# A change to a kernel

A Trainium2 kernel in raw Bass. Each change is traced through the code before it is run; then its result is given, and at the end why.

## The inputs

The reference program's inputs, by name, type and shape:

~~~text
L0_attn_x: float32 [1, 2048, 512]
L0_attn_ln1_g: float32 [512]
L0_attn_ln1_b: float32 [512]
L0_attn_ln2_g: float32 [512]
L0_attn_ln2_b: float32 [512]
L0_attn_tm_g: float32 [512]
L0_attn_tm_b: float32 [512]
L0_attn_time_decay: float32 [512]
L0_attn_time_first: float32 [512]
L0_attn_Wk: float32 [512, 512]
L0_attn_Wv: float32 [512, 512]
L0_attn_Wr: float32 [512, 512]
L0_attn_Wo: float32 [512, 512]
L0_attn_bo: float32 [512]
L0_attn_cm_g: float32 [512]
L0_attn_cm_b: float32 [512]
L0_attn_Wck: float32 [512, 2048]
L0_attn_Wcv: float32 [2048, 512]
L0_attn_Wcr: float32 [512, 512]
L0_ffn_gate_w: float32 [512, 32]
L0_ffn_e_bias: float32 [32]
L0_ffn_Wu: float32 [32, 512, 256]
L0_ffn_Wd: float32 [32, 256, 512]
L0_ffn_Wsu: float32 [512, 1024]
L0_ffn_Wsd: float32 [1024, 512]
~~~

## The kernel

This version passes the check below. Parts that the changes do not touch are left out, as marked.

~~~python
import concourse.bass as bass
from concourse import mybir
from contextlib import ExitStack
F = mybir.dt.float32
R = mybir.dt.float32r
HALF = mybir.dt.float16
I32 = mybir.dt.int32
U32 = mybir.dt.uint32
ALU = mybir.AluOpType
ACT = mybir.ActivationFunctionType
AX = mybir.AxisListType.X
P = 128
T, H = 2048, 512
NT = T // P
BT = 4
NB = NT // BT
BLK = BT * P
C = H // P
# ... lines 19 to 22 left out
E, EI, TOPK, GROUPS = 32, 256, 4, 4
# ... lines 24 to 35 left out
    def __init__(self, engine, sem, base=0):
        self.engine, self.sem, self.base, self.k = engine, sem, base, 0
# ... lines 38 to 45 left out
    engine.nop(nofuse=True)
def program(nc, a, out, scratch):
    ctx = ExitStack()
    sem_names = {}
    def sem(name):
        if name not in sem_names:
            sem_names[name] = ctx.enter_context(nc.semaphore(name))
        return sem_names[name]
    def at(name, shape, dt, kb):
        return nc.alloc_sbuf_tensor_at(name, shape, dt, offset=SBUF0 + int(kb * KB))
    with ctx:
# ... lines 57 to 59 left out
        hT_d = scratch("hT_d", [NB, P, 2, C, BLK])
# ... lines 61 to 64 left out
        open_rows = shx_d[T - BLK:T].rearrange("(n p) (u d) -> p n u d", p=P, u=2)
        spare_rows = [m[T:T + 2 * P].rearrange("(n p) (u d) -> p n u d", p=P, u=2) for m in (res_d, shx_d)]
        ident = at("ident", [P, P], F, 200.5)
        onesq = at("onesq", [P, P], F, 201)
# ... lines 69 to 79 left out
        wck = [[at(f"wck_{s}{q}", [P, C, BLK], R, 32 * n + 8 * q) for q in range(4)] for n, s in enumerate(("hi", "lo"))]
# ... lines 81 to 86 left out
        pv = at("pv", [P, C, H], F, 16)
        tmp0 = at("tmp0", [P, BT, H], F, 24)
# ... lines 89 to 92 left out
        xs = at("xs", [P, C, BLK + 1], F, 186)
        mix = [[at(f"mix_{s}{n}", [P, C, BLK], R, kb) for s, kb in zip(("hi", "lo"), kbs)]
# ... lines 95 to 98 left out
        mx = [at(f"mx{n}", [P, C, BLK], F, kb) for n, kb in enumerate((144, 172.5))]
        raws = {name: at(f"raw_{name}", [P, C, H], F, kb) for name, kb in (
            ("wr", 164.5), ("wcr", 72), ("wcv0", 88), ("wcv1", 88), ("wcv2", 172.5), ("wcv3", 172.5),
            ("wck0", 32), ("wck1", 40), ("wck2", 48), ("wck3", 56))}
        vmb = at("vmb", [P, C, P], F, 160.5)
# ... lines 104 to 106 left out
        tm_g, tm_b, decay, tf_g, om_g, tf_b, dsum, dwb, vm = (at(name, [P, C], F, 184.5 + n / 32) for n, name in enumerate(
            ("tm_g", "tm_b", "decay", "tf_g", "om_g", "tf_b", "dsum", "dwb", "vm")))
# ... lines 109 to 115 left out
        f2 = at("f2", [P, BT, H], F, 120)
        hb = at("hb", [P, BT, H], F, 128)
        xcT = [at(f"xcT_{s}", [P, C, BLK + 1], R, 136 + 8.0625 * n) for n, s in enumerate(("hi", "lo"))]
        rc = at("rc", [P, BT, H], F, 152.5)
        ra = at("ra", [P, 2, BLK], F, 160.5)
        ksp = [at(f"ksp_{s}", [P, 2, BLK], R, 164.5 + 4 * n) for n, s in enumerate(("hi", "lo"))]
        hT = [at(f"hT_{c}", [P, 2, BLK], R, kb) for c, kb in enumerate((172.5, 176.5, 196, 186))]
        gw = [at(f"gw_{s}", [P, C, E], R, 180.5 + 0.5 * n) for n, s in enumerate(("hi", "lo"))]
        gwf = at("gwf", [P, C, E], F, 181.5)
        sgT = at("sgT", [E, BLK], F, 182)
# ... lines 126 to 128 left out
        hT3 = at("hT3", [P, 2, C, BLK], R, 96)
        wsd = [at(f"wsd_{s}", [P, NSI, H], R, 32 + 16 * n) for n, s in enumerate(("hi", "lo"))]
        hTb = at("hTb", [P, 2, 2, C, BLK], R, 64)
# ... lines 132 to 141 left out
        before = at("before", [P, GROUPS, GROUPS], F, 181.5)
# ... lines 143 to 169 left out
        bank = [ctx.enter_context(nc.psum_tensor(f"bank{i}", [P, 512], F)) for i in range(8)]
        block = ctx.enter_context(nc.Block())
        RSQRT_STEPS = 2 + 9
        def rsqrt_of(dve, st, v, y, half, magic, t):
            st.do(nc.vector.tensor_scalar(half, v.bitcast(I32), 1, None, ALU.logical_shift_right))
            st.sync()
            st.do(nc.vector.tensor_scalar(magic, half, -1.0, float(0x5F3759DF), ALU.mult, ALU.add))
            guess = magic.bitcast(F)
            for _ in range(3):
                st.sync()
                st.do(nc.vector.scalar_tensor_tensor(out=t, in0=guess, scalar=-0.5, in1=guess, op0=ALU.mult, op1=ALU.mult))
                st.sync()
                st.do(nc.vector.tensor_tensor(t, t, v, ALU.mult))
                st.sync()
                st.do(nc.vector.scalar_tensor_tensor(out=y, in0=t, scalar=1.5, in1=guess, op0=ALU.add, op1=ALU.mult))
# ... lines 185 to 189 left out
        def stats(dve, st, src, eps):
            for j in range(BT):
                st.do(nc.vector.bn_stats(bns[:, j], src[:, j]))
            st.sync(apart=True)
            for j in range(BT):
                st.do(nc.vector.bn_aggr(bna[:, j], bns[:, j]))
            st.sync()
            st.do(nc.vector.tensor_scalar(nsc[:, 1], bna[:, :, 1], eps, None, ALU.add))
            st.sync()
        SETS = ((0, 1), (2, 3, 4, 5), (6, 7, 8, 9), (10, 11, 12, 13), (14, 15))
# ... lines 200 to 205 stand in the diff
                  **{f"wcv{q}": wcv[q // 2] for q in range(4)}}
        SPLIT_ORDER = ("wr", "wcv0", "wck0", "wcr", "wcv1", "wcv2", "wck1", "wck2", "wck3", "wcv3")
        def split_count(name):
            return SPLIT_ORDER.index(name) + 1
        def raw_loaded(name):
            return ("wcv_raw", 16 * int(name[3]) + 16) if name.startswith("wcv") else (f"{name}_raw", 16)
        def act_hi(act, name):
            hi, lo = SPLITS[name]
            loaded, count = raw_loaded(name)
            act.wait_ge(sem(loaded), count)
            nc.scalar.activation(flat(hi), flat(raws[name]), ACT.Copy).then_inc(sem("whi"), 1)
        def dve_lo(dve, name):
            hi, lo = SPLITS[name]
            dve.wait_ge(sem("whi"), split_count(name))
            nc.vector.tensor_tensor(flat(lo), flat(raws[name]), flat(hi), ALU.subtract).then_inc(sem("wlo"), 1)
        def dve_params(dve, st):
            dve.wait_ge(sem("pt_in"), 16 * 4)
            st.do(nc.vector.tensor_tensor(tf_g[:], tf[:], tm_g[:], ALU.mult))
            st.do(nc.vector.tensor_tensor(tf_b[:], tf[:], tm_b[:], ALU.mult))
            st.sync()
# ... lines 226 to 232 stand in the diff
            n, m = len(cur), len(prev)
            v, y, t = (chain_f[:, k, 0:2 * n + m] for k in range(3))
            for k, tile in enumerate(prev):
                st.do(nc.vector.bn_stats(bns1[:, k], xt(tile)))
            for k, tile in enumerate(cur):
                if tile % 2 == 0:
                    dve.wait_ge(sem(f"part_in{tile // 2}"), 16)
                st.do(nc.vector.bn_stats(bns0[:, k], xt(tile)))
# ... lines 241 to 246 left out
            if cur:
                st.do(nc.vector.tensor_scalar(v[:, 0:n], bna0[:, 0:n, 1], EPS_OUT, None, ALU.add))
                st.do(nc.vector.tensor_scalar(v[:, n:2 * n], bna0[:, 0:n, 1], 1.0 + EPS_IN, EPS_OUT * EPS_IN,
                                              ALU.mult, ALU.add))
            if prev:
                st.do(nc.vector.tensor_scalar(v[:, 2 * n:], bna1[:, 0:m, 1], EPS_IN, None, ALU.add))
            st.sync()
            rsqrt_of(dve, st, v, y, chain_i[:, 0, 0:2 * n + m], chain_i[:, 1, 0:2 * n + m], t)
            if prev:
                first = prev[0]
                nc.vector.tensor_copy(r2[:, first:first + m], y[:, 2 * n:]).then_inc(sem("norm_in"), 1)
                nc.vector.scalar_tensor_tensor(out=nm2[:, first:first + m], in0=bna1[:, 0:m, 0], scalar=-1.0,
                                               in1=y[:, 2 * n:], op0=ALU.mult, op1=ALU.mult).then_inc(sem("norm_in"), 1)
            if middle:
                middle()
            if cur:
# ... lines 263 to 265 left out
                for k, tile in enumerate(cur):
                    st.do(nc.vector.scalar_tensor_tensor(out=xt(tile), in0=xt(tile), scalar=bna0[:, k, 0:1],
                                                         in1=g1b[:, 0], op0=ALU.subtract, op1=ALU.mult))
                st.do(nc.vector.tensor_copy(mean0[:, first:first + n], bna0[:, 0:n, 0]))
                st.do(nc.vector.tensor_copy(rstd0[:, first:first + n], y[:, 0:n]))
                st.sync()
                for k, tile in enumerate(cur):
                    st.do(nc.vector.scalar_tensor_tensor(out=xt(tile), in0=xt(tile), scalar=y[:, n + k:n + k + 1],
                                                         in1=g1b[:, 1], op0=ALU.mult, op1=ALU.add))
                st.sync()
        def dve_mix(dve, b):
            if b >= 2:
# ... lines 278 to 284 stand in the diff
                dve.wait_ge(sem("mix_in"), b * C + C)
                nc.vector.tensor_copy(xs[:, :, 0:1], xs[:, :, BLK:BLK + 1]).then_inc(sem("xs_free"), 1)
        def pool_mix_lo(pool, b):
            hi, lo = mix[b % 2]
            for c in range(C):
                pool.wait_ge(sem("mixhi_in"), b * C + c + 1)
                nc.gpsimd.tensor_tensor(lo[:, c], mx[b % 2][:, c], hi[:, c], ALU.subtract).then_inc(sem("mixlo_in"), 1)
        def stage1_vector(dve):
            st = Steps(dve, sem("s1_dve"))
            for g in range(4):
                dve_set(dve, st, g)
# ... lines 296 to 305 stand in the diff
            dve.wait_ge(sem("wv_in"), 16)
            for c in range(C):
                nc.vector.scalar_tensor_tensor(out=pv[:, c], in0=bank[c][:], scalar=tm_g[:, c:c + 1], in1=wv[:, c],
# ... lines 309 to 319 stand in the diff
            dve.wait_ge(sem("bob_in"), 16)
            nc.vector.tensor_tensor(sbc[:], bank[1][:], bob[:], ALU.add).then_inc(sem("sbc_in"), 1)
            dve.wait_ge(sem("sbc_in"), 1)
            return front
        def act_decay(act, t):
            if t >= 8:
                act.wait_ge(sem("m_done"), t - 7)
            nc.scalar.activation(dec[:, t % 8], tdb[:], ACT.Exp, scale=ages[:, t:t + 1]).then_inc(sem("dec_in"), 1)
        def act_norm(act, g):
            act.wait_ge(sem("norm_in"), 2 * g + 2)
            for t in SETS[g]:
                nc.scalar.activation(xt(t), xt(t), ACT.Identity, bias=nm2[:, t:t + 1],
                                     scale=r2[:, t:t + 1]).then_inc(sem("n1_in"), 1)
# ... lines 333 to 339 stand in the diff
            act.wait_ge(sem("mix_in"), b * C + c + 1)
            nc.scalar.activation(hi[:, c], mx[b % 2][:, c], ACT.Copy).then_inc(sem("mixhi_in"), 1)
        def act_turned(act, b):
            for c in range(C):
                act_shifted(act, b, c)
                if c:
                    act_mix_hi(act, b, c - 1)
            act_mix_hi(act, b, C - 1)
        def act_gate(act, b, j):
            t = b * BT + j
            act.wait_ge(sem("z_in"), t + 1)
            if b == 0:
                act.wait_ge(sem("pv_in"), C)
            if t >= BT + 2:
                act.wait_ge(sem(f"zo_st{t % 2}"), 16 * (t // 2) - 16 * BT // 2)
            nc.scalar.activation(f2[:, j] if b == 0 else zo[t % 2][:], bank[6 + t % 2][:],
                                 ACT.Sigmoid).then_inc(sem("z_free"), 1)
        def stage1_scalar(act):
# ... lines 358 to 367 left out
            for c in range(C):
                nc.scalar.activation(unused[:], ages_row[:], ACT.Exp, scale=decay[:, c:c + 1],
                                     accum_out=dsum[:, c:c + 1]).then_inc(sem("dsum_in"), 1)
                act.wait_ge(sem("dsum_in"), c + 1)
# ... lines 372 to 375 left out
            act_hi(act, "wcv0")
            for t in range(12, NT):
                act_decay(act, t)
            act_norm(act, 3)
            act_turned(act, 0)
            act_norm(act, 4)
            act_hi(act, "wck0")
            act_turned(act, 1)
# ... lines 384 to 412 stand in the diff
                           allow_small_or_imprecise_dtypes=True).then_inc(sem("ages_in"), 1)
            nc.gpsimd.iota(ages_row[:], [[1, T]], base=0, channel_multiplier=0,
                           allow_small_or_imprecise_dtypes=True).then_inc(sem("ages_in"), 1)
            nc.gpsimd.memset(ident[:], 0.0).then_inc(sem("cst"), 1)
            nc.gpsimd.memset(onesq[:], 1.0).then_inc(sem("cst"), 1)
            nc.gpsimd.memset(zrow[:], 0.0).then_inc(sem("cst"), 1)
            pool.wait_ge(sem("cst"), 3)
            nc.gpsimd.affine_select(out=ident[:], in_=ident[:], compare_op=ALU.not_equal, fill=1.0, base=0,
                                    pattern=[[-1, P]], channel_multiplier=1).then_inc(sem("cst"), 1)
            nc.gpsimd.affine_select(out=tri[:], in_=onesq[:], compare_op=ALU.is_gt, fill=0.0, base=0,
                                    pattern=[[1, P]], channel_multiplier=-1).then_inc(sem("cst"), 1)
            for b in range(NB):
                pool_mix_lo(pool, b)
        def pe_decayed(pe, *tiles):
            for t in tiles:
                pe.wait_ge(sem("n1_in"), t + 1)
                pe.wait_ge(sem("dec_in"), t + 1)
                for c in range(C):
                    i = nc.tensor.matmul(bank[c][:], xt(t)[:, c * P:(c + 1) * P], dec[:, t % 8], start=t == 0,
                                         stop=t == NT - 1)
# ... lines 433 to 442 stand in the diff
            hilo = mix[b % 2]
            for j in tiles:
                t = b * BT + j
# ... lines 446 to 451 stand in the diff
            pe.wait_ge(sem("wv_in"), 16)
            pe.wait_ge(sem("pt_in"), 16 * 4)
            for h in range(C):
                for c in range(C):
                    i = nc.tensor.matmul(bank[7][:, h:h + 1], wv[:, c, h * P:(h + 1) * P], tm_b[:, c:c + 1],
                                         start=c == 0, stop=c == C - 1)
            i.then_inc(sem("wb_in"), 1)
        def pe_vmix(pe):
# ... lines 460 to 468 stand in the diff
            for h in range(C):
                i = nc.tensor.matmul(bank[1][:], vmb[:, h], wo[:, h], start=h == 0, stop=h == C - 1)
            i.then_inc(sem("srow_in"), 1)
        def stage1_tensor(pe):
            pe_decayed(pe, 0, 1)
            pe_beta(pe)
            pe_decayed(pe, *range(2, 10))
            pe.wait_ge(sem("cst"), 5)
            pe_turn(pe, 0, 0, 1, 2, 3)
            pe_decayed(pe, *range(10, 14))
            pe_turn(pe, 1, 0, 1, 2, 3)
            pe_decayed(pe, 14, 15)
# ... lines 481 to 499 stand in the diff
                for k, (l, r) in enumerate(parts):
                    i = nc.tensor.matmul(dst, lhs(l, c), rhs(r, c), start=c == 0 and k == 0,
                                         stop=c == n - 1 and k == 2)
            return i
        def vec(name):
            return a[name].partition_broadcast(P)
        x_rows = a["L0_attn_x"][0].rearrange("(b j p) d -> b p j d", j=BT, p=P)
        wck_rows = a["L0_attn_Wck"].rearrange("(c p) (q n) -> q p c n", p=P, q=4)
# ... lines 508 to 511 left out
        def sp_raw(sp, name, rows):
            sp.dma_start(raws[name][:], rows).then_inc(sem(raw_loaded(name)[0]), 16)
        def sp_x(sp, n):
            sp.dma_start((f1_flat if n < 4 else xq[:])[:, 2 * (n % 4):2 * (n % 4) + 2], x_pairs[n]).then_inc(sem(f"part_in{n}"), 16)
        def sp_gate(sp, b, *tiles):
            for j in tiles:
                t = b * BT + j
                sp.wait_ge(sem("z_free"), t + 1)
                sp.dma_start(z_d[t * P:(t + 1) * P], zo[t % 2][:]).then_inc(sem(f"zo_st{t % 2}"), 16)
# ... lines 521 to 528 left out
        def stage1_sync(sp):
# ... lines 530 to 532 left out
            for name, credit in (("u_in", 4), ("h_st", 16), ("kc_free", 2), ("klo_in", 2), ("vc_done", 2),
                                 ("loTH_in", 8), ("ht_st", 16),
# ... lines 535 to 541 left out
            for tile, v in ((tm_g, "tm_g"), (tm_b, "tm_b"), (tf, "time_first"), (decay, "time_decay")):
# ... lines 543 to 554 left out
            sp.dma_start(gwf[:], square("L0_ffn_gate_w")).then_inc(sem("gwf_in"), 16)
            sp.wait_ge(sem("cst"), 5)
            for n in range(2):
                for u in range(2):
                    for rows in spare_rows:
                        sp.dma_start(rows[:, n, u], zrow[:].bitcast(F)).then_inc(sem("spare_st"), 16)
            sp.wait_ge(sem("tr_in"), 2 * C)
            for b in range(2):
                sp.dma_start(f1[:, b], x_rows[b]).then_inc(sem("x2_in"), 16)
            store_wcv(sp, 0)
            sp.wait_ge(sem("wst"), 32)
            sp_raw(sp, "wcv1", wcv_rows[1])
# ... lines 567 to 575 stand in the diff
        TH_AT = 3
        FRONT, TAIL = 4 * BT + 2 * (STATS_STEPS + RSQRT_STEPS) + 3 * BT, STATS_STEPS + RSQRT_STEPS
        def xx(b, j):
            return f1[:, bass.ds(b & 1, 1), j].rearrange("p a d -> p (a d)")
        def dve_front_x(dve, b, x0=tmp):
            st = Steps(dve, sem("front_dve"), b * FRONT - (0 if isinstance(b, int) and b == 0 else BT))
            wait_apart(dve, sem("x2_in"), 32 if isinstance(b, int) else 16 * b + 16)
            if not isinstance(b, int):
                wait_apart(dve, sem("ht_st"), 16 * C * (b - 1) + 16)
                wait_apart(dve, sem("lg_in"), b - 1)
            for j in range(BT):
                st.do(nc.vector.tensor_scalar(x0[:, j], xx(b, j), mean0[:, bass.ds(b * BT + j, 1)],
                                              rstd0[:, bass.ds(b * BT + j, 1)], ALU.subtract, ALU.mult))
            return st
        def dve_front(dve, b, st=None, x0=tmp, before=()):
            if st is None:
                st = dve_front_x(dve, b)
            opening = isinstance(b, int) and b == 0
            if not opening:
                wait_apart(dve, sem("zl_in"), 16 * b)
            for j in range(BT):
                if opening:
                    dve.wait_ge(sem("z_free"), j + 1)
                st.do(nc.vector.tensor_tensor(f2[:, j], f2[:, j], sbc[:], ALU.mult))
            st.sync()
            for j in range(BT):
                st.do(nc.vector.tensor_tensor(f2[:, j], f2[:, j], x0[:, j], ALU.add))
            st.sync()
            if not opening:
                for j in range(BT):
                    st.do(nc.vector.tensor_tensor(xx(b, j), xx(b, j), f2[:, j], ALU.add))
            to = tmp0 if opening else f2
            for n in (0, 2):
                src = f2 if n == 0 else to
# ... lines 610 to 613 left out
                for j in range(BT):
                    st.do(nc.vector.scalar_tensor_tensor(out=to[:, j], in0=src[:, j], scalar=bna[:, j, 0:1],
                                                         in1=g2b[:, n], op0=ALU.subtract, op1=ALU.mult))
                st.sync()
                for j in range(BT):
                    i = nc.vector.scalar_tensor_tensor(out=to[:, j], in0=to[:, j], scalar=nsc[:, 2, j:j + 1],
                                                       in1=g2b[:, n + 1], op0=ALU.mult, op1=ALU.add)
                    st.do(i) if n == 0 else i.then_inc(sem("xc_in"), 1)
                if n == 0:
# ... lines 623 to 632 stand in the diff
            dve.wait_ge(sem("h_st"), 16 * b + 16)
            for j in range(BT):
                nc.vector.tensor_tensor(hb[:, j], rc[:, j], bank[j][:], ALU.mult).then_inc(sem("u_in"), 1)
        def dve_tail_b(dve, b):
            st = Steps(dve, sem("tail_dve"), b * TAIL)
            dve.wait_ge(sem("u_in"), 4 + b * BT + BT)
            for j in range(BT):
                nc.vector.tensor_tensor(xx(b, j), xx(b, j), hb[:, j], ALU.add).then_inc(sem("xp_in"), 1)
            wait_apart(dve, sem("xp_in"), b * BT + BT)
            stats(dve, st, f1[:, bass.ds(b & 1, 1)].rearrange("p a j d -> p (a j) d"), EPS_OUT)
            rsqrt(dve, st, nsc[:, 1], nsc[:, 2])
            for j in range(BT):
                nc.vector.tensor_scalar(hb[:, j], xx(b, j), bna[:, j, 0:1], nsc[:, 2, j:j + 1],
                                        ALU.subtract, ALU.mult).then_inc(sem("h_in"), 1)
            dve.wait_ge(sem("h_in"), b * BT + BT)
            assert st.k == TAIL, (st.k, TAIL)
        def dve_lo_h(dve, b):
            for c in range(C):
                dve.wait_ge(sem("hiTH_in"), b * C + c + 1)
                nc.vector.tensor_tensor(hT[c][:, 1], bank[6 + c % 2][:], hT[c][:, 0],
                                        ALU.subtract).then_inc(sem("loTH_in"), 1)
        def stage2_vector(dve, front):
# ... lines 655 to 665 stand in the diff
                nc.vector.tensor_tensor(xx(0, j), xx(0, j), f2[:, j], ALU.add).then_inc(sem("sum0_in"), 1)
            dve.wait_ge(sem("sum0_in"), BT)
            for name in ("wcv2", "wck1", "wck2", "wck3"):
                dve_lo(dve, name)
            dve_front(dve, 1, before=(lambda: dve_lo(dve, "wcv3"), lambda: None))
            dve.wait_ge(sem("wst"), 32 * 4)
            with dve.Fori(1, NB - 1) as b:
                dve_lo_xc(dve, b)
                dve_tail_a(dve, b - 1)
# ... lines 675 to 677 left out
            dve_lo_xc(dve, NB - 1)
# ... lines 679 to 684 left out
            lo3(dve, nc.vector, ORDER3[3])
            dve_lo_h(dve, NB - 1)
        def act_hi_xc(act, b, first=False):
            act.wait_ge(sem("trT_in"), b * C + 1)
            if first:
                act.wait_ge(sem("carry2"), 2)
            else:
                for s in range(2):
                    nc.scalar.activation(xcT[s][:, :, 0:1], xcT[s][:, :, BLK:BLK + 1], ACT.Copy).then_inc(sem("carry2"), 1)
# ... lines 694 to 700 stand in the diff
                act.wait_ge(sem("rcp_in"), b * BT + j + 1)
                nc.scalar.activation(rc[:, j], bank[6 + j % 2][:], ACT.Sigmoid).then_inc(sem("rc_in"), 1)
        def act_inner(act, n, i, router=None, kc=4):
            act.wait_ge(sem("kc_in"), n + 1)
            act.wait_ge(sem("klo_in"), n + 1)
            nc.scalar.activation(ra[:, i % 2], bank[kc + i % 2][:], ACT.Relu).then_inc(sem("kc_free"), 1)
            act.wait_ge(sem("kc_free"), n + 3)
            nc.scalar.activation(ra[:, i % 2], ra[:, i % 2], ACT.Square).then_inc(sem("sq"), 1)
            if router is not None:
# ... lines 710 to 712 left out
            nc.scalar.activation(ksp[0][:, i % 2], ra[:, i % 2], ACT.Copy).then_inc(sem("khi_in"), 1)
        def act_hi_h(act, b, c):
            act.wait_ge(sem("trH_in"), b * C + c + 1)
            act.wait_ge(sem("ht_st"), 16 * C * b + 16)
            nc.scalar.activation(hT[c][:, 0], bank[6 + c % 2][:], ACT.Copy).then_inc(sem("hiTH_in"), 1)
# ... lines 718 to 722 left out
                act.wait_ge(sem("lg_in"), b + 1)
                nc.scalar.activation(sgT[:], bank[5][0:E], ACT.Sigmoid).then_inc(sem("sg_in"), 1)
        def act_router_behind(act, b, i):
            if i == TH_AT:
                act_hi_h(act, b, 2)
                act_hi_h(act, b, 3)
            if i == TH_AT + 2:
                wait_apart(act, sem("tsc_in"), b + 1)
                nc.scalar.activation(scores[:, bass.ds(b * BT, BT)].rearrange("p j e -> p (j e)"), bank[6][:, 0:BT * E],
# ... lines 732 to 738 stand in the diff
            for i in range(NCI):
                act_inner(act, b * NCI + i, i, None if first else b - 1)
                if first and i in EARLY:
                    act_hi(act, EARLY[i])
# ... lines 743 to 750 stand in the diff
                act_block2(act, b)
            act_block2(act, NB - 1, last=True)
        def pool_inner(pool, n, i):
            pool.wait_ge(sem("khi_in"), n + 1)
            nc.gpsimd.tensor_tensor(ksp[1][:, i % 2], ra[:, i % 2], ksp[0][:, i % 2],
                                    ALU.subtract).then_inc(sem("klo_in"), 1)
        def stage2_gpsimd(pool):
            with pool.Fori(0, NB) as b:
# ... lines 759 to 764 left out
        def pe_inner_down(pe, n, i, last, rhs, to=0):
            pe.wait_ge(sem("klo_in"), n + 3)
            for j in range(BT):
                for k, (l, r) in enumerate(((0, 0), (0, 1), (1, 0))):
                    m = nc.tensor.matmul(bank[to + j][:], ksp[l][:, i % 2, j * P:(j + 1) * P], rhs(r),
                                         start=i == 0 and k == 0, stop=i == last and k == 2)
                if to and i == last:
                    m.then_inc(sem("sum3"), 1)
            if not (to and i == last):
                m.then_inc(sem("vc_done"), 1)
        def pe_logits(pe, b, c):
            pe.wait_ge(sem("loTH_in"), 8 + b * C + c + 1)
            for k, (l, r) in enumerate(((0, 0), (0, 1), (1, 0))):
                m = nc.tensor.matmul(bank[5][0:E], gw[l][:, c], hT[c][:, r], start=c == 0 and k == 0,
# ... lines 779 to 781 left out
        def pe_turn_norm(pe, b, c):
            if c >= 2:
                pe.wait_ge(sem("loTH_in"), 8 + b * C + c - 1)
            for j in range(BT):
                m = nc.tensor.transpose(bank[6 + c % 2][:, j * P:(j + 1) * P], hb[:, j, c * P:(c + 1) * P], ident[:])
# ... lines 787 to 804 left out
                pe_turn_norm(pe, b, 2)
                pe_logits(pe, b, 1)
                pe_turn_norm(pe, b, 3)
            if router and i == TH_AT + 2:
                pe_scores(pe, b)
        def pe_scores(pe, b):
            wait_apart(pe, sem("sg_in"), b + 1)
            for j in range(BT):
# ... lines 813 to 832 stand in the diff
                if i == 0:
                    pe.wait_ge(sem("u_in"), b * BT + 4)
                pe.wait_ge(sem(f"vr_in{i % 4}"), 64 * b + 16 * (i // 4) + 16)
                pe_inner_down(pe, b * NCI + i, i, NCI - 1, lambda s: vring[:, i % 4, s * H:(s + 1) * H])
            def up(i):
                if first and i and i % 4 == 0:
                    pe.wait_ge(sem("wlo"), split_count(f"wck{i // 4}"))
                pe_inner_up(pe, b * NCI + i, i % 4, [m[i // 4] for m in wck], lambda s, c: xcT[s][:, c, 0:BLK])
            for i in range(NCI):
                pe_inner(pe, b - 1, i, b * NCI + i, up, down, not first, b * BT + BT)
            for i in (NCI - 2, NCI - 1):
                if not last:
                    c = 2 * (i - NCI + 2)
                    pe_turn_xc(pe, b + 1, c)
# ... lines 847 to 855 stand in the diff
            with pe.Fori(1, NB - 1) as b:
                pe_block2(pe, b)
            pe_block2(pe, NB - 1, last=True)
        hT_rows = hT_d.rearrange("b p s c t -> b c p s t")
        def sp_tail2(sp, b):
            wait_apart(sp, sem("xp_in"), b * BT + BT)
            sp.dma_start(xp_rows[bass.ds(b, 1)].rearrange("a p j d -> p (a j) d"),
                         f1[:, bass.ds(b & 1, 1)].rearrange("p a j d -> p (a j) d")).then_inc(sem("xp_st"), 16)
            wait_apart(sp, sem("h_in"), b * BT + BT)
            sp.dma_start(h_rows[bass.ds(b, 1)].rearrange("a p j d -> p (a j) d"), hb[:]).then_inc(sem("h_st"), 16)
        def sp_hT(sp, b):
            for c in range(C):
                wait_apart(sp, sem("loTH_in"), 8 + b * C + c + 1)
                sp.dma_start(hT_rows[bass.ds(b, 1), c].rearrange("a p s t -> p (a s) t"),
                             hT[c][:].bitcast(F)).then_inc(sem("ht_st"), 16)
        def sp_block2(sp, b, first=False, last=False):
# ... lines 872 to 878 left out
            if not last:
# ... lines 880 to 882 left out
                sp.dma_start(f2[:], z_rows[bass.ds(b + 1, 1)].rearrange("a p j d -> p (a j) d")).then_inc(sem("zl_in"), 16)
# ... lines 884 to 930 left out
        def pe_counts(pe):
# ... lines 932 to 934 left out
            nc.tensor.matmul(bank[7][:], onesq[:], sel, start=True, stop=True).then_inc(sem("cnt_in"), 1)
# ... lines 936 to 951 left out
        def act_hi3(act, *parts):
            for which, k in parts:
# ... lines 954 to 956 left out
                nc.scalar.activation(dst, src, ACT.Copy).then_inc(sem("w3hi"), 1)
# ... lines 958 to 963 left out
        def act_block3(act, b, router=False):
# ... lines 965 to 974 left out
            for j in range(BT):
                nc.scalar.activation(so[:, j], bank[j][:], ACT.Copy).then_inc(sem("sh_in"), 1)
# ... lines 977 to 993 left out
        def pool_block3(pool, b, first=False, last=False):
# ... lines 995 to 1075 left out
        def routing_vector(dve):
# ... lines 1077 to 1088 left out
            tt(sfc, sc, ebias[:].unsqueeze(1).to_broadcast([P, NT, E]), ALU.add)
# ... lines 1090 to 1101 left out
            tt(gs, hi[:, :, 0].rearrange("p (n g) -> p n g", g=GROUPS), lo[:, :, 0].rearrange("p (n g) -> p n g", g=GROUPS), ALU.add)
# ... lines 1103 to 1109 left out
            tt(eq4, eq4, before[:].unsqueeze(1).to_broadcast(shape4), ALU.mult)
            tt(gt4, gt4, eq4, ALU.add)
            gm = small[:, 1].rearrange("p (n g) -> p n g", g=GROUPS)
            run(v.tensor_reduce(gm, gt4, AX, ALU.add))
            run(v.tensor_scalar(gm, gm, 1.5, None, ALU.is_lt))
            tt(g8, g8, small[:, 1].unsqueeze(2).to_broadcast([P, NT * GROUPS, 8]), ALU.mult)
# ... lines 1116 to 1122 left out
            ones_row = onesq[:, 0:1].to_broadcast([P, NT * E])
            run(v.tensor_tensor_scan(flat(wc), ones_row, flat(wb), 0.0, ALU.mult, ALU.add))
# ... lines 1125 to 1127 left out
            run(v.tensor_reduce(room, wa, AX, ALU.add))
            tt(room, small[:, 3, 0:NT], room, ALU.subtract)
            run(v.tensor_scalar(room, room, float(TOPK), None, ALU.add))
            tt(wc, wc, per_tile(room), ALU.is_le)
            tt(wb, wb, wc, ALU.mult)
            st.do(v.tensor_tensor(sel, wa, wb, ALU.add))
            st.sync()
            v.tensor_scalar(small[:, 4, 0:1], small[:, 3, 0:1], 1.0, None, ALU.mult).then_inc(sem("sel_in"), 1)
            tt(wa, sc, sel, ALU.mult)
            den = small[:, 5, 0:NT]
            run(v.tensor_reduce(den, wa, AX, ALU.add))
            run(v.tensor_scalar(den, den, 1e-20, None, ALU.add))
            run(v.reciprocal(den, den))
            tt(wa, wa, per_tile(den), ALU.mult)
            v.tensor_scalar(share[:], wa, ROUTE_SCALE, None, ALU.mult).then_inc(sem("share_in"), 1)
            run(v.tensor_tensor_scan(flat(wb), ones_row, flat(sel), 0.0, ALU.mult, ALU.add))
            tt(wb, wb, per_tile(four[:]), ALU.subtract)
            tt(wb, wb, sel, ALU.mult)
# ... lines 1146 to 1149 left out
            for n in range(1, NT):
                tt(wc[:, n], wc[:, n - 1], wd[:, n - 1], ALU.add)
            cnt = small[:, 6, 0:E]
            tiles_of = small[:, 6, E:2 * E]
            tt(cnt, wc[:, NT - 1], wd[:, NT - 1], ALU.add)
            run(v.tensor_scalar(cnt, cnt, float(P - 1), None, ALU.add))
# ... lines 1156 to 1160 left out
            run(v.tensor_tensor_scan(ends, onesq[:, 0:E], tiles_of, 0.0, ALU.mult, ALU.add))
            tt(first, ends, tiles_of, ALU.subtract)
            run(v.tensor_scalar(first, first, float(P), None, ALU.mult))
            run(v.tensor_copy(ends_i[:], ends))
            tt(flat(wc), flat(wc), bank[6][:], ALU.add)
            tt(wc, wc, first.unsqueeze(1).to_broadcast([P, NT, E]), ALU.add)
            slot_f = small[:, 0]
            for k in range(TOPK):
                run(v.scalar_tensor_tensor(out=wd, in0=wb, scalar=float(k + 1), in1=wc, op0=ALU.is_equal, op1=ALU.mult))
                run(v.tensor_reduce(slot_f[:, k * NT:(k + 1) * NT], wd, AX, ALU.add))
# ... lines 1171 to 1177 left out
            for k in range(TOPK):
# ... lines 1179 to 1186 left out
                v.tensor_tensor(hot_q[:, k % 2], hot_f[:], token[:].unsqueeze(2).to_broadcast(shape_q),
                                ALU.mult).then_inc(sem("hot_in"), 1)
                dve.wait_ge(sem("hot_in"), k + 1)
            for m in range(SLOT_TILES // E):
# ... lines 1191 to 1193 left out
                run(v.tensor_reduce(small[:, 3 + m // 2, (m % 2) * E:(m % 2) * E + E], cmp4[:], AX, ALU.add))
# ... lines 1195 to 1206 left out
            run(v.tensor_scalar(whole, whole, float(GROUP_MUL), float(-GROUP_MUL), ALU.mult, ALU.add))
# ... lines 1208 to 1213 left out
            run(v.scalar_tensor_tensor(out=row, in0=filled, scalar=0.0, in1=spare[:], op0=ALU.is_equal, op1=ALU.mult))
            run(v.scalar_tensor_tensor(out=row, in0=filled, scalar=-1.0, in1=row, op0=ALU.add, op1=ALU.add))
# ... lines 1216 to 1226 left out
        def owners(engine, g, n=GROUP):
# ... lines 1228 to 1247 left out
        def down3(pe, i):
            pe_inner_down(pe, N4 + i, i, NSI - 1, lambda s: wsd[s][:, i], to=2)
        def stage4_tensor(pe):
            def tin(i, t, u):
# ... lines 1252 to 1254 left out
                for c in range(C):
                    m = nc.tensor.transpose(bank[u][:, c * P:(c + 1) * P], xg[s][:, c * P:(c + 1) * P], ident[:])
# ... lines 1257 to 1265 left out
            def turn(g, u):
                pe.wait_ge(sem("s4"), g + 1)
                pe.wait_ge(sem("al4"), g + 1)
                for c in range(EI // P):
                    m = nc.tensor.transpose(bank[4 + u][:, c * P:(c + 1) * P], a4[:, u, c * P:(c + 1) * P], ident[:])
# ... lines 1271 to 1313 left out
        def stage4_scalar(act):
            def x_in(g, u):
                act.wait_ge(sem("t4"), g + 1)
                act.wait_ge(sem("u4"), g + 1)
                nc.scalar.activation(xT4[:, u], bank[u][:], ACT.Copy).then_inc(sem("xt4"), 1)
# ... lines 1319 to 1322 left out
            def a_hi(g, u):
                act.wait_ge(sem("at4"), g + 3)
                act.wait_ge(sem("d4"), g + 1)
                nc.scalar.activation(aT4[:, u, 0], bank[4 + u][:, 0:EI], ACT.Copy).then_inc(sem("ah4"), 1)
            def w_hi(g, u, e):
                act.wait_ge(sem("d4"), g + 1)
                wait_apart(act, sem("win"), e + 1)
                nc.scalar.activation(wds[:, u, 0], slot_of(wd8, e), ACT.Copy).then_inc(sem("wh4"), 1)
            def take_y(i, t, u, e, first=False):
# ... lines 1332 to 1335 left out
                nc.scalar.activation(yo[:, t % YRING], bank[6 + u][:], ACT.Copy,
# ... lines 1337 to 1373 left out
        def stage4_vector(dve):
            def square4(g, u):
                dve.wait_ge(sem("r4"), g + 3)
                nc.vector.tensor_tensor(a4[:, u], a4[:, u], a4[:, u], ALU.mult).then_inc(sem("s4"), 1)
# ... lines 1378 to 1417 left out
        def stage4_gpsimd(pool):
            def add_rows(i, k, row):
# ... lines 1420 to 1422 left out
                if not isinstance(g, int) or g > 1:
                    wait_apart(pool, sem(f"y_st{u}"), (g - u) * 8)
                pool.indirect_dma_start(out=(res_d, shx_d)[u], out_offset=bass.IndirectOffsetOnAxis(ap=row.bitcast(U32), axis=0),
                                        in_=yo[:, k % YRING], in_offset=None, compute_op=ALU.add).then_inc(sem(f"y_st{u}"), 16)
# ... lines 1427 to 1478 left out
        part_rows = lambda m: m[0:T - BLK].rearrange("(p n r) d -> p n (r d)", p=P, n=PARTS)
        rest_rows = lambda m: m[T - BLK:T].rearrange("(j p) d -> p j d", p=P)
        def stage5_sync(sp):
            passes = passes_of(sp)
            for u, rows in enumerate((res_d, shx_d)):
                wait_apart(sp, sem(f"y_st{u}"), 8 * GROUP * passes + 8 * GROUP)
                for n in range(PARTS):
                    sp.dma_start(last[u][:, n], part_rows(rows)[:, n]).then_inc(sem(f"part_in{n}"), 16)
                sp.dma_start(rest[u][:], rest_rows(rows)).then_inc(sem(f"part_in{PARTS}"), 16)
# ... lines 1488 to 1494 left out
        def stage5_vector(dve):
            for n in range(PARTS):
                dve.wait_ge(sem(f"part_in{n}"), 16 + 32)
                nc.vector.tensor_tensor(last[0][:, n], last[0][:, n], last[1][:, n], ALU.add).then_inc(sem("o5"), 1)
            dve.wait_ge(sem(f"part_in{PARTS}"), 16 + 32)
            nc.vector.tensor_tensor(rest[0][:], rest[0][:], rest[1][:], ALU.add).then_inc(sem("o5"), 1)
            dve.wait_ge(sem("o5"), PARTS + 1)
            for j in range(BT):
                dve.wait_ge(sem("sum3"), j + 1)
                nc.vector.tensor_tensor(rest[0][:, j], rest[0][:, j], bank[2 + j][:], ALU.add).then_inc(sem("o5"), 1)
# ... lines 1505 to 1559 left out
~~~

## The check

Each version is built for the chip and then run in the instruction-level simulator with its race detector on. The run must end, and the outputs must be finite and agree with the reference within bounds. A version can fail by a data race, a semaphore race, a deadlock, NaN or inf, wrong values, a read of memory that it has not written, or a refusal by the build. The simulator fills memory that was never written with NaN and refuses most reads of bytes that still belong to an earlier tile.

## Change 1, to the kernel above

~~~diff
--- before.py
+++ after.py
@@ -200,6 +200,7 @@
         f1_flat = f1[:].rearrange("p a j d -> p (a j) d")
         def xt(t):
             return f1_flat[:, t] if t < 8 else xq[:, t - 8]
+        TURNED = ((4, 5, 6, 7), (4, 5, 6, 7), (4, 5, 2, 3), (4, 5, 2, 3))
         def flat(m):
             return m[:].rearrange("p c n -> p (c n)")
         SPLITS = {"wr": wr, "wcr": wcr, **{f"wck{q}": [wck[0][q], wck[1][q]] for q in range(4)},
@@ -226,7 +227,10 @@
             st.do(nc.vector.tensor_tensor(om_g[:], tm_g[:], tf_g[:], ALU.subtract))
             st.do(nc.vector.tensor_copy(xs[:, :, 0:1], tf_b[:].unsqueeze(2)))
             st.sync()
-            nc.vector.tensor_copy(dwb[:], tf_b[:]).then_inc(sem("xs_free"), 1)
+            nc.vector.tensor_copy(vm[:], tf_b[:]).then_inc(sem("xs_free"), 1)
+            dve.wait_ge(sem("wb_in"), 1)
+            dve.wait_ge(sem("dsum_in"), C)
+            nc.vector.tensor_tensor(dwb[:], bank[7][:, 0:C], dsum[:], ALU.mult).then_inc(sem("dwb_in"), 1)
         def dve_set(dve, st, g, middle=None):
             cur = SETS[g] if g < len(SETS) else ()
             prev = SETS[g - 1] if g else ()
@@ -278,7 +282,7 @@
                 dve.wait_ge(sem("z_in"), (b - 1) * BT)
             for c in range(C):
                 dve.wait_ge(sem("xs_in"), b * C + c + 1)
-                nc.vector.scalar_tensor_tensor(out=mx[b % 2][:, c], in0=bank[4 + c % 2][:],
+                nc.vector.scalar_tensor_tensor(out=mx[b % 2][:, c], in0=bank[TURNED[b][c]][:],
                                                scalar=tf_g[:, c:c + 1], in1=xs[:, c, 0:BLK],
                                                op0=ALU.mult, op1=ALU.add).then_inc(sem("mix_in"), 1)
             if b + 1 < NB:
@@ -296,10 +300,6 @@
             dve_set(dve, st, 4, middle=lambda: (dve_params(dve, st), dve_mix(dve, 0)))
             dve_set(dve, st, 5)
             dve_lo(dve, "wr")
-            dve.wait_ge(sem("wb_in"), 1)
-            dve.wait_ge(sem("dsum_in"), C)
-            dve.wait_ge(sem("xs_free"), 2)
-            nc.vector.tensor_tensor(dwb[:], bank[7][:, 0:C], dsum[:], ALU.mult).then_inc(sem("dwb_in"), 1)
             dve_mix(dve, 1)
             dve_lo(dve, "wcv0")
             dve.wait_ge(sem("m_done"), NT)
@@ -309,11 +309,10 @@
                                                op0=ALU.mult, op1=ALU.mult).then_inc(sem("pv_in"), 1)
             dve_lo(dve, "wck0")
             dve.wait_ge(sem("dwb_in"), 1)
-            dve.wait_ge(sem("vm_in"), 1)
-            nc.vector.tensor_tensor(vm[:], bank[0][:, 0:C], dwb[:], ALU.add).then_inc(sem("vmc"), 1)
-            dve.wait_ge(sem("vmc"), 1)
             for c in range(C):
-                nc.vector.tensor_scalar(vmb[:, c], onesq[:], vm[:, c:c + 1], None, ALU.mult).then_inc(sem("vmb_in"), 1)
+                dve.wait_ge(sem("vm_in"), c + 1)
+                nc.vector.tensor_scalar(vmb[:, c], bank[0][:, c * P:(c + 1) * P], dwb[:, c:c + 1], None,
+                                        ALU.add).then_inc(sem("vmb_in"), 1)
             front = dve_front_x(dve, 0, tmp0)
             dve_lo(dve, "wcr")
             dve.wait_ge(sem("srow_in"), 1)
@@ -333,7 +332,7 @@
         def act_shifted(act, b, c):
             act.wait_ge(sem("xs_free"), b + 1)
             act.wait_ge(sem("tr_in"), b * C + c + 1)
-            nc.scalar.activation(xs[:, c, 1:BLK + 1], bank[4 + c % 2][:], ACT.Identity, bias=tm_b[:, c:c + 1],
+            nc.scalar.activation(xs[:, c, 1:BLK + 1], bank[TURNED[b][c]][:], ACT.Identity, bias=tm_b[:, c:c + 1],
                                  scale=om_g[:, c:c + 1]).then_inc(sem("xs_in"), 1)
         def act_mix_hi(act, b, c):
             hi, lo = mix[b % 2]
@@ -384,29 +383,33 @@
             act_hi(act, "wcr")
             for j in range(BT):
                 act_gate(act, 0, j)
-            act_shifted(act, 2, 0)
-            act_shifted(act, 2, 1)
+            for c in range(C):
+                act_shifted(act, 2, c)
+            act_mix_hi(act, 2, 0)
+            act_mix_hi(act, 2, 1)
+            act_gate(act, 1, 0)
+            act_mix_hi(act, 2, 2)
+            act_mix_hi(act, 2, 3)
+            act_gate(act, 1, 1)
             act_hi(act, "wcv1")
-            act_mix_hi(act, 2, 0)
-            act_gate(act, 1, 0)
-            act_mix_hi(act, 2, 1)
-            for c in (2, 3):
-                act_shifted(act, 2, c)
-                act_mix_hi(act, 2, c)
-            for j in range(1, BT):
-                act_gate(act, 1, j)
-            act_shifted(act, 3, 0)
-            act_shifted(act, 3, 1)
+            act_gate(act, 1, 2)
+            act_gate(act, 1, 3)
+            for c in range(C):
+                act_shifted(act, 3, c)
             act_gate(act, 2, 0)
-            act_gate(act, 2, 1)
             act_mix_hi(act, 3, 0)
             act_mix_hi(act, 3, 1)
-            for c in (2, 3):
-                act_shifted(act, 3, c)
-                act_mix_hi(act, 3, c)
+            act_gate(act, 2, 1)
+            act_mix_hi(act, 3, 2)
+            act_mix_hi(act, 3, 3)
             for j in (2, 3):
                 act_gate(act, 2, j)
-            for j in range(BT):
+            for j in (0, 1):
+                act_gate(act, 3, j)
+            act.wait_ge(sem("gwf_in"), 16)
+            nc.scalar.activation(gw[0][:], gwf[:], ACT.Copy).then_inc(sem("gwhi"), 1)
+            act_hi_xc(act, 0, first=True)
+            for j in (2, 3):
                 act_gate(act, 3, j)
         def stage1_gpsimd(pool):
             nc.gpsimd.iota(ages[:], [[-P, NT]], base=T - 1, channel_multiplier=-1,
@@ -433,10 +436,14 @@
                 i.then_inc(sem("m_done"), 1)
         def pe_turn(pe, b, *chunks):
             for c in chunks:
-                if b * C + c >= 2:
-                    pe.wait_ge(sem("mix_in"), b * C + c - 1)
+                if b and TURNED[b][c] != TURNED[b - 1][c]:
+                    pe.wait_ge(sem("pv_in"), C)
+                elif b:
+                    pe.wait_ge(sem("mix_in"), (b - 1) * C + c + 1)
+                elif c == 3:
+                    pe.wait_ge(sem("dwb_in"), 1)
                 for j in range(BT):
-                    i = nc.tensor.transpose(bank[4 + c % 2][:, j * P:(j + 1) * P],
+                    i = nc.tensor.transpose(bank[TURNED[b][c]][:, j * P:(j + 1) * P],
                                             xt(b * BT + j)[:, c * P:(c + 1) * P], ident[:])
                 i.then_inc(sem("tr_in"), 1)
         def pe_gate(pe, b, *tiles):
@@ -446,6 +453,8 @@
                 pe.wait_ge(sem("mixlo_in"), b * C + C)
                 if t >= 2:
                     pe.wait_ge(sem("z_free"), t - 1)
+                else:
+                    pe.wait_ge(sem("mix_in"), C + 3 + t)
                 split_product(bank[6 + t % 2][:], lambda s, c: hilo[s][:, c, j * P:(j + 1) * P],
                               lambda s, c: wr[s][:, c], C).then_inc(sem("z_in"), 1)
         def pe_beta(pe):
@@ -460,9 +469,9 @@
             pe.wait_ge(sem("pv_in"), C)
             for h in range(C):
                 for c in range(C):
-                    i = nc.tensor.matmul(bank[0][:, h:h + 1], pv[:, c, h * P:(h + 1) * P], onesq[:, 0:1],
+                    i = nc.tensor.matmul(bank[0][:, h * P:(h + 1) * P], pv[:, c, h * P:(h + 1) * P], onesq[:],
                                          start=c == 0, stop=c == C - 1)
-            i.then_inc(sem("vm_in"), 1)
+                i.then_inc(sem("vm_in"), 1)
         def pe_row(pe):
             pe.wait_ge(sem("vmb_in"), C)
             pe.wait_ge(sem("wo_in"), 16)
@@ -481,19 +490,18 @@
             pe.wait_ge(sem("wlo"), split_count("wr"))
             pe_gate(pe, 0, 0)
             pe_vmix(pe)
-            pe.wait_ge(sem("dwb_in"), 1)
             pe_gate(pe, 0, 1)
             pe_row(pe)
             pe_gate(pe, 0, 2, 3)
-            pe_turn(pe, 2, 0, 1)
-            pe_gate(pe, 1, 0)
-            pe_turn(pe, 2, 2, 3)
-            pe_gate(pe, 1, 1, 2, 3)
-            pe_turn(pe, 3, 0, 1)
-            pe_gate(pe, 2, 0, 1)
-            pe_turn(pe, 3, 2, 3)
-            pe_gate(pe, 2, 2, 3)
-            pe_gate(pe, 3, 0, 1, 2, 3)
+            pe_turn(pe, 2, 0, 1, 2, 3)
+            pe_gate(pe, 1, 0, 1, 2, 3)
+            pe_turn(pe, 3, 0, 1, 2, 3)
+            pe_gate(pe, 2, 0, 1, 2, 3)
+            pe_gate(pe, 3, 0, 1)
+            pe.wait_ge(sem("mix_in"), NB * C)
+            for c in range(C):
+                pe_turn_xc(pe, 0, c)
+            pe_gate(pe, 3, 2, 3)
         def split_product(dst, lhs, rhs, n):
             parts = [(0, 0), (0, 1), (1, 0)]
             for c in range(n):
@@ -567,9 +575,10 @@
             sp_gate(sp, 1, 0, 1, 2, 3)
             sp_gate(sp, 2, 0, 1, 2, 3)
             sp.wait_ge(sem("tr_in"), NB * C)
+            sp_gate(sp, 3, 0, 1)
             for q in (2, 3):
                 sp_raw(sp, f"wck{q}", wck_rows[q])
-            sp_gate(sp, 3, 0, 1, 2, 3)
+            sp_gate(sp, 3, 2, 3)
             store_wcv(sp, 1)
             sp.wait_ge(sem("z_in"), NT)
             sp_raw(sp, "wcv2", wcv_rows[2])
@@ -623,10 +632,10 @@
                     st.sync()
             dve.wait_ge(sem("xc_in"), b * BT + BT)
             assert st.k == FRONT - (BT if opening else 0), (st.k, FRONT)
-        def dve_lo_xc(dve, b):
+        def dve_lo_xc(dve, b, first=False):
             for c in range(C):
                 dve.wait_ge(sem("hiT_in"), b * C + c + 1)
-                nc.vector.tensor_tensor(xcT[1][:, c, 1:BLK + 1], bank[6 + c % 2][:], xcT[0][:, c, 1:BLK + 1],
+                nc.vector.tensor_tensor(xcT[1][:, c, 1:BLK + 1], bank[TURNED[-1][c] if first else 6 + c % 2][:], xcT[0][:, c, 1:BLK + 1],
                                         ALU.subtract).then_inc(sem("loT_in"), 1)
         def dve_tail_a(dve, b):
             dve.wait_ge(sem("vc_done"), 2 + NCI * (b + 1))
@@ -655,11 +664,11 @@
             dve.wait_ge(sem("par2_in"), 16 * 4)
             dve_front(dve, 0, front, tmp0, before=(
                 lambda: dve_mix(dve, 2), lambda: dve_mix(dve, 3)))
-            dve_lo(dve, "wcv1")
-            dve.wait_ge(sem("z_in"), NB * BT)
+            dve.wait_ge(sem("z_in"), (NB - 1) * BT)
             for s in range(2):
                 nc.vector.memset(xcT[s][:, :, 0:1].bitcast(F), 0.0).then_inc(sem("carry2"), 1)
-            dve_lo_xc(dve, 0)
+            dve_lo(dve, "wcv1")
+            dve_lo_xc(dve, 0, first=True)
             dve.wait_ge(sem("gwhi"), 1)
             nc.vector.tensor_tensor(gw[1][:], gwf[:], gw[0][:], ALU.subtract).then_inc(sem("gwlo"), 1)
             for j in range(BT):
@@ -694,7 +703,7 @@
                 act.wait_ge(sem("carry2"), 2 + 2 * b)
             for c in range(C):
                 act.wait_ge(sem("trT_in"), b * C + c + 1)
-                nc.scalar.activation(xcT[0][:, c, 1:BLK + 1], bank[6 + c % 2][:], ACT.Copy).then_inc(sem("hiT_in"), 1)
+                nc.scalar.activation(xcT[0][:, c, 1:BLK + 1], bank[TURNED[-1][c] if first else 6 + c % 2][:], ACT.Copy).then_inc(sem("hiT_in"), 1)
         def act_rc(act, b):
             act.wait_ge(sem("u_in"), b * BT + 4)
             for j in range(BT):
@@ -732,7 +741,8 @@
                                      ACT.Copy).then_inc(sem("sc_in"), 1)
         EARLY = {0: "wcv2", 1: "wck1", 2: "wck2", 3: "wck3", 5: "wcv3"}
         def act_block2(act, b, first=False, last=False):
-            act_hi_xc(act, b, first)
+            if not first:
+                act_hi_xc(act, b)
             act_rc(act, b)
             if first:
                 gates_stored(act)
@@ -743,8 +753,6 @@
                 if not first:
                     act_router_behind(act, b - 1, i)
         def stage2_scalar(act):
-            act.wait_ge(sem("gwf_in"), 16)
-            nc.scalar.activation(gw[0][:], gwf[:], ACT.Copy).then_inc(sem("gwhi"), 1)
             act_block2(act, 0, first=True)
             act.wait_ge(sem("wst"), 32 * 4)
             with act.Fori(1, NB - 1) as b:
@@ -813,20 +821,25 @@
                 m = nc.tensor.transpose(bank[6][:, j * E:(j + 1) * E], sgT[:, j * P:(j + 1) * P], ident[0:E, 0:E])
             m.then_inc(sem("tsc_in"), 1)
         def pe_turn_xc(pe, b, c):
-            rows = tmp0 if isinstance(b, int) and b == 0 else f2
+            opening = isinstance(b, int) and b == 0
+            rows = tmp0 if opening else f2
+            to = bank[TURNED[-1][c] if opening else 6 + c % 2]
             if c == 0:
                 pe.wait_ge(sem("xc_in"), b * BT + BT)
-                pe.wait_ge(sem("loTH_in"), 4 + b * C)
-            if c >= 2:
+                if not opening:
+                    pe.wait_ge(sem("loTH_in"), 4 + b * C)
+            if c >= 2 and not opening:
                 pe.wait_ge(sem("loT_in"), b * C + c - 1)
             for j in range(BT):
-                m = nc.tensor.transpose(bank[6 + c % 2][:, j * P:(j + 1) * P], rows[:, j, c * P:(c + 1) * P], ident[:])
+                m = nc.tensor.transpose(to[:, j * P:(j + 1) * P], rows[:, j, c * P:(c + 1) * P], ident[:])
             m.then_inc(sem("trT_in"), 1)
         def pe_block2(pe, b, first=False, last=False):
             pe.wait_ge(sem("loT_in"), b * C + C)
             for j in range(BT):
                 if j >= 2:
                     pe.wait_ge(sem("rc_in"), b * BT + j - 1)
+                elif first:
+                    pe.wait_ge(sem("z_free"), NT - 1 + j)
                 split_product(bank[6 + j % 2][:], lambda s, c: xcT[s][:, c, 1 + j * P:1 + (j + 1) * P],
                               lambda s, c: wcr[s][:, c], C).then_inc(sem("rcp_in"), 1)
             def down(i):
@@ -847,9 +860,6 @@
                     pe_turn_xc(pe, b + 1, c + 1)
                 down(i)
         def stage2_tensor(pe):
-            pe.wait_ge(sem("z_free"), NT)
-            for c in range(C):
-                pe_turn_xc(pe, 0, c)
             pe.wait_ge(sem("wlo"), max(split_count("wcr"), split_count("wck0")))
             pe_block2(pe, 0, first=True)
             pe.wait_ge(sem("gwlo"), 1)
~~~

### Trace

1. Hunks in order.
- `TURNED`: PSUM bank per block and chunk.
- `dve_params`: dummy copy goes to `vm`; the `dwb` product (reads `bank[7][:, 0:C]`; `wb_in`, `dsum_in`, `dwb_in`) moves here.
- `dve_mix`: reads `bank[TURNED[b][c]]`.
- `stage1_vector`: old `dwb` block removed, with its `xs_free` wait.
- `vmb[:, c]` is read from `bank[0][:, c*P:(c+1)*P]` after `vm_in >= c+1`; `vmc` is gone.
- `act_shifted`: bank from `TURNED`.
- `stage1_scalar`: reordered; the `gw[0]` copy and `act_hi_xc(0)` move in.
- `pe_turn`: new waits and banks.
- `pe_gate`: `mix_in` wait for t<2.
- `pe_vmix`: output 128 columns per h, rhs `onesq[:]`, `vm_in` incremented per h.
- `stage1_tensor`: reordered; `dwb_in` wait removed; `pe_turn_xc(0)` moves in.
- `stage1_sync`: `sp_gate(3)` split around the raw loads.
- `dve_lo_xc`, `act_hi_xc`, `pe_turn_xc`: block 0 uses banks 4,5,2,3.
- `stage2_vector`: the `z_in` wait drops from 16 to 12; `dve_lo("wcv1")` moves.
- `act_block2`, `stage2_scalar`, `stage2_tensor`: moved parts removed; `pe_block2` waits on `z_free`.

2. `pe_vmix` against the `vmb` loop. Question: does VectorE read `bank[0]` while TensorE still writes it? In the old code `i.then_inc(sem("vm_in"), 1)` stood outside the h loop, so the single read came after all 16 matmuls. The increment now sits inside the h loop.
- h=0: four matmuls write columns 0..127 of `bank[0]` on all 128 partitions; `vm_in`=1.
- h=1: columns 128..255, `vm_in`=2. h=2: columns 256..383. h=3: columns 384..511, `vm_in`=4.
- No wait stands between the h groups, so TensorE issues them back to back.
- VectorE, c=0: `dve.wait_ge(sem("vm_in"), c + 1)` passes at 1, then the `tensor_scalar` reads `bank[0][:, 0:128]`.

`bank[0]` is `[P, 512]` fp32, one 2 KiB bank per partition. The VectorE waits before this loop are `m_done`, `wv_in`, `whi` (for `wck0`) and `dwb_in`. None depends on the matmuls of h=1..3. TensorE cannot start `pe_vmix` before `pv_in` = 4, which VectorE gives just ahead of this loop. The Trainium skill, "PSUM — Partial Sum Buffer", states that two engines on one bank and quadrant at once collide even on disjoint columns, and that a guard must go by bank, not by address. The reads for c=0, 1, 2 are unordered with the writes of the later h groups in the same quadrants. Only c=3 is covered, by `vm_in` = 4. This is an unordered TensorE write and VectorE read on one bank.

3. Values of `vmb`. `pv[:, c, hP:(h+1)P].T @ onesq` gives the column sum on every one of 128 columns, and adding `dwb[:, c]` equals the old `onesq * vm`. `start=c == 0` of group h+1 clears the bits of the bank, not the data, and group h is complete by then. One PSUM tensor input plus an SBUF pointer scalar is legal on VectorE. The arithmetic is unchanged.

4. `dwb` in `dve_params`. The removed `xs_free >= 2` wait ordered the dummy write to `dwb`; that dummy now writes `vm`, which the printed lines no longer read. `pe_beta` needs only `wv_in` and `pt_in` and runs early, so `wb_in` arrives. The `dsum` loop precedes `act_norm(act, 3)` in ScalarE; its waits at lines 358 to 367 are left out. TensorE's overwrite of `bank[7]` in `pe_turn(0, 3)` waits on `dwb_in`, which VectorE raises before `dve_mix(0)`, so no cycle forms there.

5. `pe_turn` banks.
- b=0: banks 4,5,6 are first use; bank 7 after `dwb_in`.
- b=1: same banks, waits `mix_in >= c+1`. `dve_mix(0, c)` waited for `xs_in >= c+1`, so ScalarE's read is covered too.
- b=2: c=0,1 reuse 4,5 with `mix_in >= 5, 6`; c=2,3 take banks 2,3 after `pv_in >= 4`, the last read of those banks.
- b=3: waits `mix_in >= 9..12`, the reads of block 2.

ScalarE and VectorE on one bank: VectorE reads after `xs_in`, and ScalarE's next read of that bank follows `tr_in`. Each reuse has its wait.

6. `pe_gate` t=0,1. Banks 6 and 7 held chunks 2,3 of block 1, read as mix counts 4+2+1=7 and 8. The wait is `C + 3 + t` = 7, 8, which matches. `dve_mix(1)` comes before the `pv` loop, so the count is reached. The removed `dwb_in` wait is implied by step 5.

7. Progress through the new order. Question: is there a cycle?
- `dve_mix(2)` needs `z_in >= 4` and `xs_in` 9..12. ScalarE gives these after `act_gate(0, *)` and `tr_in` 9..12, and TensorE turns block 2 after gates 0..3.
- Gates of block 1 need `z_free` 3..6, given by `act_gate` t=2..5; t=4,5 follow `act_mix_hi(2, *)`, which needs only `dve_mix(2)`.
- `act_hi("wcv1")` needs the raw load, issued before `sp_gate(1)`.
- `act_gate` t=6 needs `zo_st0 >= 16`, the store of t=4.
- `dve_mix(3)` needs `z_in >= 8` and `xs_in` 13..16; both come.
- `pe_turn_xc(0)` needs `mix_in` = 16 and `xc_in` = 4, from `dve_front(0)`, which needs only `z_free` 1..4 and the mixes.
- `act_hi_xc(0)` needs `carry2` = 2, given after `z_in >= 12`; gates 14, 15 follow on both engines with `z_free` 13, 14 already raised.

The printed waits resolve in this order.

8. Early `xcT` writes. `xcT[0]` spans 136 to 144.02 KiB and `xcT[1]` 144.06 to 152.08; `mx[0]` spans 144 to 152. Its last readers are `act_mix_hi(2)` and `pool_mix_lo(2)`. VectorE's writes follow `z_in >= 12`, whose gates waited on `mixlo_in >= 12`. ScalarE's write follows `trT_in`, later on TensorE than those gates. Whether `mix[1]`, still read by gates 14 and 15, overlaps `xcT` depends on offsets in lines 95 to 98, which are left out.

9. Block 0 of `xc`. Banks 4,5,2,3 are distinct, written after `mix_in` = 16; VectorE reads after `hiT_in`. `pe_block2` waits `loT_in >= 4` before anything reuses them. Banks 6,7 wait `z_free >= 15, 16`, the sigmoids of t=14, 15: the count is right.

10. `gw[0]` at 180.5 KiB begins where `mx[1]` (172.5 + 8) ends, so the earlier copy does not touch it; other stage-1 tenants are left out. The `wck2`/`wck3` raw loads only move later.

11. Weighing. Counts, values and progress hold in steps 3 to 7 and 9; step 8 leaves one place undecided by the printed lines. Step 2 is the one fault the printed lines show: no semaphore orders VectorE's reads of `bank[0]` for c=0..2 against the matmuls of later h. It lies in stage 1, ahead of the open place in step 8. It would go unreported only if VectorE arrives late and conflicts are judged by timing or by bytes. The forecast is a PSUM bank conflict on `bank[0]`.

Verdict before the run: it fails with a data race (chance of passing: 27 in 100).

### Result

The version failed with a data race.

~~~text
PsumBankConflict: PSUM bank conflict (core 0): DVE READ(bank0) and the earlier PE WRITE(bank0) both use PSUM bank 0, partitions 0-31, and nothing orders them: the earlier instruction is PE instruction #138 and engine DVE is only synchronized with PE instructions through #128.
Prior Instruction I-6241 :  PE Matmult out=[dt.float32@bank0_set+384:[[512, 128], [1, 128]]] in=[dt.float32@onesq_50_set:[[128, 128], [1, 128]], dt.float32@pv_77_set+896:[[2048, 128], [1, 128]]] start_tensor_calc=False stop_tensor_calc=False tile_size=(128, 128) tile_position=(0, 0) 
Current Instruction I-4309 : DVE TensorScalarPtr wait:S[vm_in]>=1 out=[dt.float32@vmb_106_set:[[512, 128], [1, 128]]] in=[dt.float32@bank0_set:[[512, 128], [1, 128]], dt.float32@dwb_118_set:[[4, 128], [1, 1]]] op0=AluOpType.add reverse0=False op1=AluOpType.bypass reverse1=False apply_transpose=False is_tensor_scalar_addr=False is_scalar_tensor_tensor=False is_tensor_tensor_scan=False negate_second_output=False  update:S[vmb_in]++1
Prior Instruction Traceback:
  File 
~~~

## Trying a fix

Step 2 found this. PE #138 writes `bank0_set+384` from `pv_77_set+896`, so h=3, c=1; the DVE read waits only `vm_in`>=1, PE #128, the end of h=0. A repair can make the first `bank[0]` read wait for all `C` groups.

~~~diff
--- before.py
+++ after.py
@@ -310,6 +310,6 @@
             dve_lo(dve, "wck0")
             dve.wait_ge(sem("dwb_in"), 1)
+            dve.wait_ge(sem("vm_in"), C)
             for c in range(C):
-                dve.wait_ge(sem("vm_in"), c + 1)
                 nc.vector.tensor_scalar(vmb[:, c], bank[0][:, c * P:(c + 1) * P], dwb[:, c:c + 1], None,
                                         ALU.add).then_inc(sem("vmb_in"), 1)
~~~

`vm_in` reaches 4 only after the last `bank[0]` matmul, so every `vmb` read follows all of TensorE's writes there. The four groups need only `pv_in`, already given, so the wait adds no cycle. The column sums and the new bank layout stay. The remaining risk is a fault hidden behind this one: the early `xcT` writes beside `mix[1]`, or the early `gw[0]` copy, whose neighbours are partly left out. That risk is moderate. Chance of passing: 77 in 100.

The patched version passed the check.

The run confirms that waiting for all `C` groups removes the conflict, and neither risk named in the forecast showed in the simulator; the patched version was not run on a chip. The patch cures the fault. With one bank shared, it gives up the overlap of VectorE's first `vmb` adds with later groups, and the change's per-group handoff. One increment after the h loop, with a wait for 1, would mend it too. With each group in a free bank of its own, the change's `vm_in >= c + 1` would be enough for each read.

## Why change 1 failed

The rule comes from the Trainium skill, "PSUM — Partial Sum Buffer": two engines that access one bank and quadrant at once collide even on disjoint columns, so a guard must go by bank and quadrant, not by address. Before the change, the single increment after all 16 matmuls protected the read.

On a chip, by that page, an overlap in time raises `PSUM_COLLISION` and can corrupt the values read into `vmb` (not run).

The trace in hindsight. Step 2 decided it.

The message settles the doubt of step 11: the conflict is reported per bank and quadrant for lack of ordering, on disjoint columns.

Steps 4, 7, 8 and 10 rested partly on left-out lines: the ScalarE waits before `dsum`, the middle of `dve_front`, the `mix` offsets and the other tenants near `gw[0]`. The patched version keeps those places as the change left them, so the simulator accepts them; that settles nothing for a chip. The trace named no second fault, and the run showed none.

To carry over. When a semaphore increment moves inside a matmul loop so that a reader can start on the first piece, check that each piece has its own PSUM bank or quadrant, or that a wait orders the later writes against the read. Disjoint columns of one bank do not separate a TensorE write from a VectorE read.
